# A change to a kernel

A Trainium2 kernel in Tile. Each change is traced through the code before it is run; then its result is given, and at the end why.

## The inputs

The reference program's inputs, by name, type and shape:

~~~text
L0_attn_u: float32 [2, 1024, 128]
L0_attn_W_in: float32 [772, 128]
L0_attn_conv_w: float32 [512, 4]
L0_attn_conv_b: float32 [512]
L0_attn_dt_bias: float32 [4]
L0_attn_A_log: float32 [4]
L0_attn_D: float32 [4]
L0_attn_norm_weight: float32 [256]
L0_attn_W_out: float32 [128, 256]
L0_ffn_w1: float32 [8, 128, 64]
L0_ffn_b1: float32 [8, 64]
L0_ffn_w2: float32 [8, 64, 128]
L0_ffn_b2: float32 [8, 128]
L0_ffn_centroids: float32 [8, 128]
L0_ffn_w_route: float32 [8, 128]
L1_attn_Wq: float32 [128, 128]
L1_attn_Wk: float32 [128, 128]
L1_attn_Wv: float32 [128, 128]
L1_attn_Wb: float32 [128]
L1_attn_ln_g: float32 [128]
L1_attn_ln_b: float32 [128]
L1_ffn_router_w: float32 [8, 128]
L1_ffn_experts_bias: float32 [8]
L1_ffn_w1: float32 [8, 128, 256]
L1_ffn_w3: float32 [8, 128, 256]
L1_ffn_w2: float32 [8, 256, 128]
L1_ffn_sw1: float32 [1, 128, 256]
L1_ffn_sw3: float32 [1, 128, 256]
L1_ffn_sw2: float32 [1, 256, 128]
L2_attn_ln_g: float32 [128]
L2_attn_ln_b: float32 [128]
L2_attn_w_qkv: float32 [128, 384]
L2_attn_b_qkv: float32 [384]
L2_attn_w_gate: float32 [128, 128]
L2_attn_b_gate: float32 [128]
L2_attn_w_proj: float32 [128, 128]
L2_attn_b_proj: float32 [128]
L2_ffn_norm1_w: float32 [128]
L2_ffn_Wq: float32 [128, 128]
L2_ffn_Wk: float32 [128, 32]
L2_ffn_Wv: float32 [128, 32]
L2_ffn_Wo: float32 [128, 128]
L2_ffn_norm2_w: float32 [128]
L2_ffn_router_w: float32 [128, 8]
L2_ffn_router_b: float32 [8]
L2_ffn_W1: float32 [8, 128, 512]
L2_ffn_b1: float32 [8, 512]
L2_ffn_W2: float32 [8, 128, 512]
L2_ffn_b2: float32 [8, 512]
L2_ffn_W3: float32 [8, 512, 128]
L2_ffn_b3: float32 [8, 128]
L3_attn_norm_w: float32 [128]
L3_attn_op_w: float32 [128, 128]
L3_attn_op_b: float32 [128]
L3_attn_f_in_w: float32 [514, 64]
L3_attn_f_conv_w: float32 [384, 4]
L3_attn_f_conv_b: float32 [384]
L3_attn_f_dt_bias: float32 [2]
L3_attn_f_A_log: float32 [2]
L3_attn_f_D: float32 [2]
L3_attn_f_gnorm_w: float32 [128]
L3_attn_f_outp_w: float32 [64, 128]
L3_attn_b_in_w: float32 [514, 64]
L3_attn_b_conv_w: float32 [384, 4]
L3_attn_b_conv_b: float32 [384]
L3_attn_b_dt_bias: float32 [2]
L3_attn_b_A_log: float32 [2]
L3_attn_b_D: float32 [2]
L3_attn_b_gnorm_w: float32 [128]
L3_attn_b_outp_w: float32 [64, 128]
L3_ffn_router_w: float32 [16, 128]
L3_ffn_router_bias: float32 [16]
L3_ffn_up_proj: float32 [16, 128, 64]
L3_ffn_gate_proj: float32 [16, 128, 64]
L3_ffn_down_proj: float32 [16, 64, 128]
L3_ffn_sh_gate: float32 [128, 128]
L3_ffn_sh_up: float32 [128, 128]
L3_ffn_sh_down: float32 [128, 128]
~~~

## The kernel

This version passes the check below. Parts that the changes do not touch are left out, as marked.

~~~python
from contextlib import ExitStack
import numpy as np
import concourse.bacc as bacc
import concourse.bass as bass
import concourse.tile as tile
from concourse import mybir
from concourse.bass_utils import run_bass_kernel_spmd
F32 = mybir.dt.float32
F32R = mybir.dt.float32r
I32 = mybir.dt.int32
AF = mybir.ActivationFunctionType
ALU = mybir.AluOpType
AX = mybir.AxisListType
PSUM = bass.MemoryType.PSUM
DRAM = bass.MemoryType.DRAM
P = 128
NB, SEQ = 2, 1024
T = NB * SEQ
NT = T // P
TPB = SEQ // P
G = 4
NG = NT // G
LATE = [b * NG // NB + n for n in range(NG // NB) for b in range(NB)]
BIG = 1e30
def blocks_of(rows, E):
    return (2 * T + E * (rows - 1)) // rows
MOST = max(r // P * blocks_of(r, E) for r, E in ((P, 8), (2 * P, 8), (P, 16)))
class Pack:
    def __init__(self):
        self.parts, self.at, self.n = [], {}, 0
    def add(self, name, a):
        a = np.asarray(a)
        rows, dims = a.shape[0], a.shape[1:]
        flat = np.zeros((P, int(np.prod(dims))), np.float32)
        flat[:rows] = a.reshape(rows, -1)
        self.at[name] = (rows, self.n, dims)
# ... lines 37 to 40 left out
class View:
    def __init__(self, t, pack):
        self.t, self.at = t, pack.at
    def __getitem__(self, name):
        rows, off, dims = self.at[name]
        n = int(np.prod(dims))
        ap = self.t[:rows, off : off + n]
# ... lines 48 to 126 left out
def pack_l2(i):
# ... lines 128 to 136 left out
    half = P // 2
    theta = f(1.0) / f(10000.0) ** (np.arange(half, dtype=f) / f(half))
    ang = np.arange(SEQ, dtype=f)[:, None] * theta[None, :].astype(f)
    ang = ang.astype(f).reshape(TPB, P, half).transpose(1, 0, 2)
# ... lines 141 to 173 left out
def pack_l3(i):
# ... lines 175 to 182 left out
    for d in "fb":
        k.add(d + "cb", per_channel(i[f"L3_attn_{d}_conv_b"], 3))
        for n in ("dt_bias", "A_log"):
            k.add(d + n, rows_to_all(i[f"L3_attn_{d}_{n}"]))
# ... lines 187 to 211 left out
class Kern:
    def __init__(self, tc, c):
        self.tc, self.nc, self.c = tc, tc.nc, c
        self.turn = 0
    def copy(self, out, in_):
        self.turn += 1
        if self.turn % 2:
            self.nc.scalar.copy(out, in_)
        else:
            self.nc.vector.tensor_copy(out, in_)
    def mm(self, out, lhsT, rhs, start=True, stop=True):
        self.nc.tensor.matmul(out, lhsT=lhsT, rhs=rhs, start=start, stop=stop)
    def to_feature_major(self, ps, src, dst, g):
        pt = ps.tile([P, G, P], F32, name="tp", tag="ps")
        for j in range(G):
            self.nc.tensor.transpose(pt[:, j, :], src(g * G + j), self.c["ident"])
        self.copy(dst[:, g * G * P : (g + 1) * G * P], pt.rearrange("p a b -> p (a b)"))
    def rsqrt(self, out, in_, mul, eps):
        nc = self.nc
# ... lines 231 to 237 stand in the diff
        for j in range(n):
# ... lines 239 to 252 stand in the diff
        if xs is not None:
            keep_rows(self, xs, xn, g)
        self.to_feature_major(ps, lambda i: xn[:, i, :], self.xT, g)
        self.mean_squares(self.ms[:, g * G : (g + 1) * G], mv, rs)
    def sumsq(self, pool, out, in_):
        junk = pool.tile([P, in_.free_size()], F32, name="junk", tag="junk", bufs=2)
        self.nc.scalar.activation(junk, in_, AF.Square, accum_out=out)
    def softplus(self, pool, out, x, shape):
        nc = self.nc
        t = lambda n: pool.tile(shape, F32, name="sp" + n, tag="sp" + n)
        e, s, s2, q = t("e"), t("s"), t("s2"), t("q")
        nc.vector.scalar_tensor_tensor(e, x, -1.0, x, ALU.mult, ALU.min)
        nc.scalar.activation(e, e, AF.Exp)
        nc.vector.tensor_scalar_add(s, e, 2.0)
        nc.vector.reciprocal(s, s)
        nc.vector.tensor_mul(s, s, e)
        nc.vector.tensor_mul(s2, s, s)
        nc.vector.tensor_scalar_mul(q, s2, 1.0 / 17.0)
        for k in (15, 13, 11, 9, 7, 5, 3):
            nc.vector.scalar_tensor_tensor(q, q, 1.0 / k, s2, ALU.add, ALU.mult)
        nc.vector.scalar_tensor_tensor(q, q, 1.0, s, ALU.add, ALU.mult)
        nc.vector.tensor_scalar_max(out, x, 0.0)
        nc.vector.scalar_tensor_tensor(out, q, 2.0, out, ALU.mult, ALU.add)
    def top2(self, pool, lg, E):
# ... lines 277 to 280 left out
        for n in range(2):
# ... lines 282 to 289 left out
            if n == 0:
                rest = pool.tile(big, F32, name="rrest", tag="rrest")
                nc.vector.scalar_tensor_tensor(rest, hot, -3e38, cur, ALU.mult, ALU.add)
# ... lines 293 to 304 left out
    def logits(self, pool, ps, xT, w, bias, E):
        pl = ps.tile([P, NT, E], F32, name="plg", tag="ps")
        for i in range(NT):
            self.mm(pl[:, i, :], xT[:, i * P : (i + 1) * P], w)
# ... lines 309 to 311 left out
    def add_scaled(self, acc, i, out, w):
        self.nc.vector.scalar_tensor_tensor(acc[:, i, :], out, w, acc[:, i, :], ALU.mult, ALU.add)
class StateSpace:
    def __init__(self, K, pool, ps, parts):
        self.K, self.pool, self.ps, self.parts = K, pool, ps, parts
        for k, m in enumerate(parts):
            m["state"], m["halo"], m["front"], m["key"] = {}, {}, {}, k
    def steps(self, dt):
        K, pool, ps, parts = self.K, self.pool, self.ps, self.parts
# ... lines 321 to 334 left out
        for k, m in enumerate(parts):
            na = tile(f"na{k}", [P, H])
            nc.scalar.activation(na, m["A_log"], AF.Exp)
            nc.vector.scalar_tensor_tensor(dA[:, k], dt[:, k], -1.0, na.unsqueeze(1).to_broadcast([P, NT, H]), ALU.mult, ALU.mult)
# ... lines 339 to 343 left out
    def stacked(self, units):
        K, ps = self.K, self.ps
        nc = K.nc
        W = G * P
        made = []
        for m, b, n in units:
            nx = m["H"] // 2
            tile = lambda name, shape, bufs=2: self.pool.tile(shape, F32, name="u" + name, tag="u" + name, bufs=bufs)
            xs, sz = tile("xs", [P, nx + 2, W]), tile("sz", [P, nx, W])
# ... lines 353 to 355 left out
            made.append((m, xs, sz, [X[:, b, l0 + near : l0 + near + W], X[:, b, l0 + far : l0 + far + W]]))
            m["front"][b, n] = xs, sz
        for k in range(nx + 2):
            for m, xs, sz, cols in made:
# ... lines 360 to 362 left out
                nc.scalar.activation(xs[:, k, :], px, AF.Silu, bias=m["cb"][:, k : k + 1])
        for k in range(nx):
            banks = []
            for m, xs, sz, cols in made:
# ... lines 367 to 369 left out
            for (m, xs, sz, cols), pz in zip(made, banks):
                nc.scalar.activation(sz[:, k, :], pz, AF.Silu)
    def front(self, units, busy=False):
        nc, K, ps = self.K.nc, self.K, self.ps
        pool = nc.vector if busy else nc.gpsimd
        W = G * P
        tl = lambda a, j: a[:, j * P : (j + 1) * P]
        made = []
        for m, b, n in units:
            nx = m["H"] // 2
            tile = lambda name, shape, bufs=2: self.pool.tile(shape, F32, name="u" + name, tag="u" + name, bufs=bufs)
            xr, xs, sz = tile("xr", [P, nx + 2, W + 3]), tile("xs", [P, nx + 2, W]), tile("sz", [P, nx, W])
# ... lines 382 to 386 left out
            made.append((m, xr, xs, sz, slice(self.start(m, b, n) * P, (self.start(m, b, n) + G) * P)))
            m["front"][b, n] = xs, sz
        for k in range(nx + 2):
            banks = []
            for m, xr, xs, sz, cols in made:
                banks.append(ps.tile([P, W], F32, name="px", tag="ps"))
                K.mm(banks[-1], tl(m["wx"], k), m["xT"][:, cols])
            for (m, xr, xs, sz, cols), px in zip(made, banks):
                base = 0 if m["back"] else 3
                nc.scalar.activation(xs[:, k, :], px, AF.Identity, bias=m["cb"][:, k : k + 1], scale=m["cw"][:, k, 3:4])
                K.copy(xr[:, k, base : base + W], px)
                for t in range(3):
                    at = 3 - t if m["back"] else t
                    nc.vector.scalar_tensor_tensor(xs[:, k, :], xr[:, k, at : at + W], m["cw"][:, k, t : t + 1], xs[:, k, :], ALU.mult, ALU.add)
                nc.scalar.activation(xs[:, k, :], xs[:, k, :], AF.Silu)
        for (m, b, n), (_, xr, _, _, _) in zip(units, made):
# ... lines 403 to 406 left out
        for k in range(nx):
            banks = []
            for m, xr, xs, sz, cols in made:
                banks.append(ps.tile([P, W], F32, name="pz", tag="ps"))
                K.mm(banks[-1], tl(m["wz"], k), m["xT"][:, cols])
            for (m, xr, xs, sz, cols), pz in zip(made, banks):
# ... lines 413 to 416 left out
    def unit(self, m, b, n, busy=False):
        K, ps = self.K, self.ps
# ... lines 419 to 423 left out
        xs, sz = m["front"].pop((b, n))
        four = [P, G, P]
        W = G * P
        tile = lambda name, shape, bufs=2: self.pool.tile(shape, F32, name="u" + name, tag="u" + name, bufs=bufs)
        bank = lambda name, shape=[P, W]: ps.tile(shape, F32, name=name, tag="ps")
# ... lines 429 to 449 left out
        for k in range(nx + 1):
            pt = bank("pt", four)
            for j in range(G):
                nc.tensor.transpose(pt[:, j, :], tl(xs[:, k, :], j), c["ident"])
# ... lines 454 to 459 left out
        for j in range(G):
            K.mm(pcb[:, j, :], tl(xs[:, nx, :], j), tl(xs[:, nx + 1, :], j))
# ... lines 462 to 469 left out
        for a, j in enumerate(order):
# ... lines 471 to 476 left out
            for k in range(nx):
# ... lines 478 to 480 left out
                for h in range(2):
                    half = slice(64 * h, 64 * h + 64)
                    nc.vector.scalar_tensor_tensor(new[:, k, half], state[:, k, half], m["dec"][:, i0 + j, 2 * k + h : 2 * k + h + 1], pst[:, k, half], ALU.mult, ALU.add)
# ... lines 484 to 488 left out
        for k in range(nx):
            py = bank("py")
            for j in range(G):
                for h in range(2):
                    half = slice(64 * h, 64 * h + 64)
                    K.mm(py[half, j * P : (j + 1) * P], xdt[:, k, j, half], E[:, j, 2 * k + h, :])
            nc.vector.scalar_tensor_tensor(y[:, k, :], xs[:, k, :], m["D"][:, k : k + 1], py, ALU.mult, ALU.add)
            live = [(j, st) for j, st in states if st is not None]
            pi = bank("pi")
            for j, st in live:
                K.mm(tl(pi, j), st[:, k, :], tl(xs[:, nx + 1, :], j))
            at = slice(min(j for j, _ in live) * P, (max(j for j, _ in live) + 1) * P)
            t = tile("t", [P, W])
            nc.vector.tensor_mul(t[:, at], pi[:, at], eA[:, k, at])
            pool.tensor_add(y[:, k, at], y[:, k, at], t[:, at])
            pool.tensor_mul(y[:, k, :], y[:, k, :], sz[:, k, :])
            nc.scalar.activation(sq[k], y[:, k, :], AF.Square)
        for j in range(G):
            for k in range(nx):
                K.mm(pss[:, j : j + 1], tl(sq[k], j), c["ones"][:, :1], k == 0, k == nx - 1)
        r = tile("r", [P, G])
        K.rsqrt(r, pss, 1.0 / (P * nx), 1e-5)
        po = bank("pyo", four)
        for j in range(G):
            for k in range(nx):
                K.mm(po[:, j, :], tl(y[:, k, :], j), m["wo"][:, k, :], k == 0, k == nx - 1)
        for j in range(G):
# ... lines 516 to 522 stand in the diff
        pf = es.enter_context(tc.tile_pool(name="f0", bufs=1))
        sa = es.enter_context(tc.tile_pool(name="sa0", bufs=5, space=PSUM))
        sf = es.enter_context(tc.tile_pool(name="sf0", bufs=3, space=PSUM))
        for g in range(NG):
            K.norm(g, sf)
        cs = pf.tile([8, 1], F32, name="cs")
        cn = pf.tile([8, P], F32, name="cn")
        nc.scalar.activation(cn, w["cent"], AF.Square, accum_out=cs)
        nc.scalar.activation(cs, cs, AF.Sqrt)
        nc.vector.tensor_scalar_max(cs, cs, 1e-12)
        nc.vector.reciprocal(cs, cs)
        nc.vector.tensor_scalar_mul(cn, w["cent"], cs)
        pcn = sf.tile([P, 8], F32, name="pcn", tag="ps")
        K.mm(pcn, cn, c["ident"][:8, :8])
        wr = pf.tile([P, 20], F32, name="wr")
        nc.vector.tensor_copy(wr[:, :8], pcn)
        nc.vector.tensor_copy(wr[:, 8:16], w["wr"])
        nc.vector.tensor_copy(wr[:, 16:], w["wdt"])
        pl = sf.tile([P, NT, 20], F32, name="pl", tag="ps")
        for i in range(NT):
            K.mm(pl[:, i, :], xT[:, i * P : (i + 1) * P], wr)
# ... lines 544 to 552 left out
        m = dict(H=4, back=False, xT=xT, wz=w["wz"], wx=w["wx"], cw=w["cw"], cb=w["cb"], dt_bias=w["dt_bias"], A_log=w["A_log"], D=w["D"], wo=wo, out=out)
# ... lines 554 to 558 left out
        nc.vector.tensor_scalar_mul(rn, K.ms, float(P))
# ... lines 560 to 566 left out
        (m1, _), (m2, _) = K.top2(pf, lg, 8)
# ... lines 568 to 585 left out
        nc.vector.scalar_tensor_tensor(b2, high.bitcast(F32), e["blow"], e["b2"], ALU.mult, ALU.add)
# ... lines 587 to 591 left out
        for g in LATE:
            pt = sf.tile([32, G, P], F32, name="pgt", tag="ps")
            for j in range(G):
                K.mm(pt[:, j, :], gates4[:, g * G + j, :], c["ident"])
            gT, high = (pf.tile([32, G, P], F32R, name=n, bufs=2) for n in ("gT", "gTh"))
            nc.scalar.copy(high, pt)
            nc.vector.scalar_tensor_tensor(gT, high.bitcast(F32), e["glow"], pt, ALU.mult, ALU.add)
            hT = pf.tile([P, 4, 512], F32, name="hT", bufs=2)
            for k in range(4):
                ph = sf.tile([P, 512], F32, name="ph", tag="ps")
                K.mm(ph, e["w1"][:, k * P : (k + 1) * P], xT[:, g * 512 : (g + 1) * 512])
                nc.scalar.activation(hT[:, k, :], ph, AF.Gelu, bias=e["b1"][:, k : k + 1])
                pg = sf.tile([P, 512], F32, name="pg", tag="ps")
                K.mm(pg, spread[:, k * P : (k + 1) * P], gT.rearrange("p a b -> p (a b)"))
                nc.vector.tensor_mul(hT[:, k, :], hT[:, k, :], pg)
            po = sf.tile([P, G, P], F32, name="po", tag="ps")
            for j in range(G):
                for k in range(4):
                    K.mm(po[:, j, :], hT[:, k, j * P : (j + 1) * P], e["w2"][:, k, :], k == 0, False)
                K.mm(po[:, j, :], gT[:, j, :], b2, False, True)
            acc = pf.tile([P, G, P], F32, name="acc", bufs=2)
# ... lines 613 to 619 stand in the diff
    with ExitStack() as es:
        pa = es.enter_context(tc.tile_pool(name="a1", bufs=1))
        pg = es.enter_context(tc.tile_pool(name="g1", bufs=1))
# ... lines 623 to 628 stand in the diff
            w12 = K.pair_softmax(pf, m1, m2)
        pe = es.enter_context(tc.tile_pool(name="e1", bufs=1))
        loaded = {}
        def load_rows(n0):
            loaded[n0] = pf.tile([P, 2, P], F32, name="xb", bufs=3)
            for n in range(n0, min(n0 + 2, d.n)):
                d.load(loaded[n0][:, n - n0, :], n)
        def block(n0):
            if n0 == 0:
                load_rows(0)
                load_rows(2)
            if n0 + 4 < d.n:
                load_rows(n0 + 4)
            pair = range(n0, min(n0 + 2, d.n))
            m = len(pair)
            xb = loaded.pop(n0)
            tw = []
            for n in pair:
                tw.append(pf.tile([P, 768], F32, name="tw", bufs=4))
                d.weights(tw[-1], n, inp["rows"])
            pt = sf.tile([P, 2, P], F32, name="pxb", tag="ps")[:, :m, :]
            for r in range(m):
                nc.tensor.transpose(pt[:, r, :], xb[:, r, :], c["ident"])
            xbT = pf.tile([P, 2, P], F32, name="xbT", bufs=2)[:, :m, :]
            K.copy(xbT, pt)
            pgt = sf.tile([P, 2, 2, P], F32, name="pgb", tag="ps")[:, :m]
            put = sf.tile([P, 2, 2, P], F32, name="pub", tag="ps")[:, :m]
            for r in range(m):
                for k in range(2):
                    K.mm(pgt[:, r, k, :], tw[r][:, k * P : (k + 1) * P], xbT[:, r, :])
                    K.mm(put[:, r, k, :], tw[r][:, 256 + k * P : 256 + (k + 1) * P], xbT[:, r, :])
            hb = pf.tile([P, 2, 2, P], F32, name="hb", bufs=2)[:, :m]
            sg = pf.tile([P, 2, 2, P], F32, name="sgb", bufs=2)[:, :m]
            nc.scalar.activation(sg, pgt, AF.Silu)
            nc.vector.tensor_mul(hb, sg, put)
            po = sf.tile([P, 2, P], F32, name="pob", tag="ps")[:, :m, :]
            for r in range(m):
                for k in range(2):
                    K.mm(po[:, r, :], hb[:, r, k, :], tw[r][:, 512 + k * P : 512 + (k + 1) * P], k == 0, k == 1)
            yb = pf.tile([P, 2, P], F32, name="yb", bufs=4)[:, :m, :]
            K.copy(yb, po)
            for r, n in enumerate(pair):
                d.store(yb[:, r, :], n)
# ... lines 672 to 674 left out
        nc.sync.dma_start(t13[:, 0, :], inp["sw1"][0])
        nc.sync.dma_start(t13[:, 1, :], inp["sw3"][0])
        nc.sync.dma_start(t2, inp["sw2"][0].rearrange("(k p) m -> p k m", p=P))
        def shared(g):
            rhs = xT[:, g * 512 : (g + 1) * 512]
            hT = pe.tile([P, 2, 512], F32, name="hT")
            for k in range(2):
                pgt = sf.tile([P, 512], F32, name="pgt", tag="ps")
                put = sf.tile([P, 512], F32, name="put", tag="ps")
# ... lines 684 to 688 left out
            po = sf.tile(four, F32, name="po", tag="ps")
# ... lines 690 to 696 left out
        def delta(g):
# ... lines 698 to 702 left out
            for j in range(G):
                i = g * G + j
                pk = sa.tile([P, 257], F32, name="pk", tag="ps")
                K.mm(pk, xT[:, i * P : (i + 1) * P], w["wkvb"])
# ... lines 707 to 720 left out
            K.mm(pq, w["wq"], xT[:, g * 512 : (g + 1) * 512])
            nc.scalar.mul(flat(grp(qT, g)), pq, float(P) ** -0.5)
            kT, kbT = tmp("kT"), tmp("kbT")
            for src, dst in ((kg, kT), (kb, kbT)):
                pt = sa.tile(four, F32, name="pkt", tag="ps")
                for j in range(G):
                    nc.tensor.transpose(pt[:, j, :], src[:, j, :], c["ident"])
# ... lines 728 to 789 left out
                K.mm(po, AT[:, i, :], u, t == 0, True)
                nc.scalar.copy(o[:, i, :], po)
                if t < TPB - 1:
                    psn = sa.tile([P, P], F32, name="pS", tag="ps")
                    K.mm(psn, kn[:, i, :], u)
                    Sn = pg.tile([P, P], F32, name="S", tag="S", bufs=4)
                    if t == 0:
                        nc.vector.tensor_copy(Sn, psn)
                    else:
                        nc.vector.tensor_add(Sn, S[b], psn)
                    S[b] = Sn
        def close(g):
            mv, rs = K.moments(pg, lambda j: o[:, g * G + j, :], G, 1e-5, "lo")
            for j in range(G):
                i = g * G + j
                nc.vector.tensor_scalar(o[:, i, :], o[:, i, :], mv[:, j, 0:1], rs[:, j : j + 1], ALU.subtract, ALU.mult)
            nc.gpsimd.tensor_mul(grp(o, g), grp(o, g), w["g"].unsqueeze(1).to_broadcast(four))
# ... lines 807 to 821 stand in the diff
            scan(t)
        for g in LATE[NB:]:
            close(g)
        for g in range(NG):
            shared(g)
# ... lines 827 to 832 stand in the diff
def layer2(K, x, xn, xT, w, inp):
    nc, tc, c = K.nc, K.tc, K.c
    four = [P, G, P]
    flat = lambda a: a.rearrange("p a b -> p (a b)")
    with ExitStack() as es:
        keep = es.enter_context(tc.tile_pool(name="k2", bufs=1))
        s = keep.tile([P, NT, P], F32, name="s")
        h = keep.tile([P, NT, P], F32, name="h")
        with ExitStack() as e1:
            pf = e1.enter_context(tc.tile_pool(name="f2", bufs=1))
            seqs = [Attention(K, pf, xn, w, h, b) for b in range(NB)]
            ms = K.ms
            with tc.tile_pool(name="sn2", bufs=8, space=PSUM) as sn, tc.tile_pool(name="p2", bufs=1) as pp:
                n1 = w["n1"].rearrange("p (f two) -> p f two", two=2)
                turn = {}
                for n, a in (("cos", 0), ("sin", 0), ("cos", 1), ("sin", 1)):
                    turn[n, a] = pp.tile([P, TPB, 64], F32, name=f"{n}{a}")
                    nc.gpsimd.tensor_mul(turn[n, a], w[n], n1[:, :, a].unsqueeze(1).to_broadcast([P, TPB, 64]))
                for a in seqs:
                    a.prepare(pp, sn, ms, turn)
            pl = e1.enter_context(tc.tile_pool(name="l2", bufs=1))
            for a in seqs:
                a.loop = pl
            with tc.manual_schedule(engines={mybir.EngineType.PE}):
                with ExitStack() as e3:
                    sm = e3.enter_context(tc.tile_pool(name="sm2", bufs=3, space=PSUM))
                    sc = e3.enter_context(tc.tile_pool(name="sc2", bufs=2, space=PSUM))
                    so = e3.enter_context(tc.tile_pool(name="so2", bufs=1, space=PSUM))
                    softmax_attention(K, pf, sm, sc, so, seqs)
        with ExitStack() as e2:
            pa = e2.enter_context(tc.tile_pool(name="a2", bufs=1))
            pf = e2.enter_context(tc.tile_pool(name="m2", bufs=1))
            sa = e2.enter_context(tc.tile_pool(name="sa2", bufs=3, space=PSUM))
            sf = e2.enter_context(tc.tile_pool(name="sf2", bufs=5, space=PSUM))
            hT = pf.tile([P, T], F32, name="hnT")
            rs = pf.tile([P, NT], F32, name="rs")
            hn = pf.tile([P, NT, P], F32, name="hn")
            for g in range(NG):
                for i in range(g * G, g * G + G):
                    K.sumsq(pf, rs[:, i : i + 1], h[:, i, :])
                K.rsqrt(rs[:, g * G : (g + 1) * G], rs[:, g * G : (g + 1) * G], 1.0 / P, 1e-6)
                for i in range(g * G, g * G + G):
                    nc.vector.scalar_tensor_tensor(hn[:, i, :], h[:, i, :], rs[:, i : i + 1], w["n2"], ALU.mult, ALU.mult)
                keep_rows(K, inp["lists"][0], hn, g)
                K.to_feature_major(sf, lambda i: hn[:, i, :], hT, g)
            with tc.tile_pool(name="r2", bufs=1) as pr:
                (m1, h1), (m2, h2) = K.top2(pr, K.logits(pr, sf, hT, w["wr"], w["br"], 8), 8)
# ... lines 880 to 887 stand in the diff
                loaded[n] = pf.tile([P, 2, P], F32, name="xb", bufs=3)
                for r in range(2):
                    d.load(loaded[n][:, r, :], 2 * n + r)
            for n in range(d.n):
                for m in range(0 if n == 0 else n + 2, min(n + 3, d.n)):
                    load_rows(m)
                for _ in range(turns.count(n)):
                    next(linear)
                t = pf.tile([P, inp["rows"].shape[2]], F32, name="tw", bufs=3)
                d.weights(t, n, inp["rows"])
                xb = loaded.pop(n)
                pt = sf.tile([P, 2, P], F32, name="pxb", tag="ps")
                for r in range(2):
                    nc.tensor.transpose(pt[:, r, :], xb[:, r, :], c["ident"])
                xbT = pf.tile([P, 2 * P], F32, name="xbT", bufs=2)
                K.copy(xbT, flat(pt))
                hh = pe.tile([P, 4, 2 * P], F32, name="hh", bufs=2)
                for k0 in (0, 2):
                    p1 = sf.tile([P, 2, 2 * P], F32, name="p1", tag="ps")
                    p2 = sf.tile([P, 2, 2 * P], F32, name="p2", tag="ps")
                    for k in (k0, k0 + 1):
                        K.mm(p1[:, k - k0, :], t[:, k * P : (k + 1) * P], xbT)
                        K.mm(p2[:, k - k0, :], t[:, 512 + k * P : 512 + (k + 1) * P], xbT)
                        sg = pf.tile([P, 2 * P], F32, name="sg", bufs=2)
                        nc.scalar.activation(sg, p1[:, k - k0, :], AF.Silu, bias=t[:, 1536 + k : 1537 + k])
                        nc.vector.scalar_tensor_tensor(hh[:, k, :], p2[:, k - k0, :], t[:, 1540 + k : 1541 + k], sg, ALU.add, ALU.mult)
                po = sf.tile([P, 2, P], F32, name="po", tag="ps")
                for r in range(2):
                    for k in range(4):
                        K.mm(po[:, r, :], hh[:, k, r * P : (r + 1) * P], t[:, 1024 + k * P : 1024 + (k + 1) * P], k == 0, k == 3)
                yb = pf.tile([P, 2, P], F32, name="yb", bufs=3)
# ... lines 919 to 924 stand in the diff
                nc.vector.tensor_mul(grp(h, g), grp(h, g), grp(s, g))
                nc.vector.tensor_add(grp(x, g), grp(x, g), grp(h, g))
                K.norm(g, sf, inp["lists"][0])
class Dispatch:
    def __init__(self, K, keep, pool, ps, h1, h2, E, R, lists):
        self.K, self.n, self.R, self.E = K, blocks_of(R, E), R, E
        self.xs, self.ys = lists
        self.out = []
        nc, tc, c = K.nc, K.tc, K.c
        big = [P, NT, E]
        flat = lambda a: a.rearrange("p a b -> p (a b)")
        tile = lambda n, shape, dt=F32: pool.tile(shape, dt, name="d" + n, tag="d" + n)
        lt, ones, both = tile("lt", [P, P], F32R), tile("on", [P, P], F32R), tile("bo", big, F32R)
        nc.vector.tensor_copy(lt, c["lt"])
        nc.vector.tensor_copy(ones, c["ones"])
        nc.vector.tensor_add(both, h1, h2)
# ... lines 941 to 969 left out
        nc.vector.scalar_tensor_tensor(place, first.unsqueeze(1).to_broadcast(big), float(R), place, ALU.mult, ALU.add)
# ... lines 971 to 975 left out
        whole = tile("wh", [P, 2 * NT], I32)
        nc.vector.tensor_copy(whole, flat(at))
        digits = []
        for n, (op, by) in (("hi", (ALU.logical_shift_right, 7)), ("lo", (ALU.bitwise_and, P - 1))):
            part, as_f = tile(n + "i", [P, 2 * NT], I32), tile(n, [P, 2 * NT])
# ... lines 981 to 983 left out
        rows = self.n * (R // P)
        wide = rows + rows % 2
# ... lines 986 to 997 left out
        self.to, self.of_token = (keep.tile([P, wide], I32, name=n) for n in ("dto", "dfrom"))
        nc.vector.tensor_scalar_add(self.to, pi, float(2 * T))
# ... lines 1000 to 1005 left out
        self.of = keep.tile([P, self.n], I32, name="dof")
        nc.vector.tensor_scalar_min(self.of, ex, float(E - 1))
    def load(self, dst, n):
        self.K.nc.gpsimd.indirect_dma_start(dst, None, self.xs, bass.IndirectOffsetOnAxis(self.of_token[:, n : n + 1], 0))
    def weights(self, dst, n, rows):
        nc = self.K.nc
        e = nc.values_load(self.of[0:1, n : n + 1], engines=[mybir.EngineType.SP], min_val=0, max_val=self.E - 1, skip_runtime_bounds_check_because="a count of experts, at most E - 1")
        nc.sync.dma_start(dst, rows[bass.ds(e, 1)].rearrange("e p m -> p (e m)"))
    def store(self, src, n):
        d = self.K.nc.gpsimd.indirect_dma_start(self.ys, bass.IndirectOffsetOnAxis(self.to[:, n : n + 1], 0), src, None, bounds_check=2 * T - 1, oob_is_err=False)
# ... lines 1016 to 1018 left out
    def fetch(self, pool, acc, g, weights):
        nc, tc = self.K.nc, self.K.tc
        slots = self.ys.rearrange("(k i p) d -> p k i d", k=2, p=P)
        for k, wk in enumerate(weights):
            y = pool.tile([P, G, P], F32, name="yt", tag="yt", bufs=4)
            d = nc.sync.dma_start(y, slots[:, k, g * G : (g + 1) * G, :])
            for q in self.out:
                tc.add_manual_dep(d.ins, q.ins.name, mybir.DependencyInfo(mybir.DependencyClass.Sync, mybir.DependencyReason.DATA), reason="slots of any block")
# ... lines 1027 to 1029 left out
def keep_rows(K, xs, src, g):
    K.nc.sync.dma_start(xs.rearrange("(i p) d -> p i d", p=P)[:, g * G : (g + 1) * G, :], grp(src, g))
def linear_attention(K, pa, sa, xT, ms, w, s):
# ... lines 1033 to 1037 left out
    K.rsqrt(r2, ms, 1.0, 1e-5)
# ... lines 1039 to 1044 left out
    for g in range(NG):
# ... lines 1046 to 1049 left out
        for j in range(G):
            i = g * G + j
            pq = sa.tile([P, 512], F32, name="pqg", tag="ps")
            K.mm(pq, xT[:, i * P : (i + 1) * P], wq)
            nc.vector.tensor_add(qg[:, j, 384:], pq[:, 384:], bq[:, 384:])
            nc.vector.scalar_tensor_tensor(qg[:, j, :384], pq[:, :384], r2[:, i : i + 1], bq[:, :384], ALU.mult, ALU.add)
            nc.scalar.activation(sig[:, j, :], qg[:, j, 384:], AF.Sigmoid, accum_out=gsum[:, j : j + 1])
        kvs.memset(qg[:, :, 384:400], 1.0)
        nc.vector.tensor_scalar(gsum, gsum, 1.0 / P, 1e-5, ALU.mult, ALU.add)
        nc.vector.reciprocal(gsum, gsum)
        qk, e = two("qk", [P, G, 256], 2), two("e", [P, G, 256])
        for j in range(G):
            nc.vector.scalar_tensor_tensor(qk[:, j, :].rearrange("p (a b) -> p a b", b=P), qg[:, j, :256].rearrange("p (a b) -> p a b", b=P), gsum[:, j : j + 1], sig[:, j, :].unsqueeze(1).to_broadcast([P, 2, P]), ALU.mult, ALU.mult)
# ... lines 1063 to 1114 left out
        nc.vector.tensor_add(grp(s, g), pp, w["bp"].unsqueeze(1).to_broadcast(four))
        yield
class Attention:
    def __init__(self, K, pf, xn, w, h, b):
        self.K, self.pf, self.xn, self.w, self.h, self.b = K, pf, xn, w, h, b
        self.mT, self.ao = {}, {}
    def parts(self, pp, dst, src, low):
        high = pp.tile([P, 512], F32R, name="high", tag="high", bufs=2)
        self.K.nc.scalar.copy(high, src)
        self.K.nc.vector.scalar_tensor_tensor(dst, high.bitcast(F32), low, src, ALU.mult, ALU.add)
    def prepare(self, pp, sc, ms, turn):
        K, pf, xn, w, b = self.K, self.pf, self.xn, self.w, self.b
        nc, c = K.nc, K.c
        four = [P, G, P]
        xrT = pp.tile([P, SEQ], F32, name="xrT", bufs=2)
        rs = pp.tile([P, TPB], F32, name="ars", bufs=2)
# ... lines 1131 to 1137 stand in the diff
            pair = xw.rearrange("p t (f two) -> p t f two", two=2)
            xe, xo = pair[:, :, :, 0], pair[:, :, :, 1]
            at = slice(g * G, g * G + G)
            cose, sine, coso, sino = (turn[n, a][:, at, :] for a in range(2) for n in ("cos", "sin"))
            xr = pp.tile(four, F32, name="xr", bufs=2)
            t2 = pp.tile([P, G, 64], F32, name="t2", bufs=2)
            t3 = pp.tile([P, G, 64], F32, name="t3", bufs=2)
            nc.gpsimd.tensor_mul(xr[:, :, :64], xe, cose)
            nc.gpsimd.tensor_mul(t2, xo, sino)
            nc.gpsimd.tensor_sub(xr[:, :, :64], xr[:, :, :64], t2)
            nc.gpsimd.tensor_mul(xr[:, :, 64:], xe, sine)
            nc.gpsimd.tensor_mul(t3, xo, coso)
            nc.gpsimd.tensor_add(xr[:, :, 64:], xr[:, :, 64:], t3)
            K.to_feature_major(sc, lambda i: xr[:, i % G, :], xrT, g)
        self.qT = qT = pf.tile([P, 4, SEQ], F32R, name="qT", bufs=2)
        self.kT = kT = pf.tile([P, SEQ], F32R, name="kT", bufs=2)
# ... lines 1154 to 1177 left out
    def maxima(self, sb, shared, sm):
        K, pf, qT, kT = self.K, self.pf, self.qT, self.kT
# ... lines 1180 to 1184 left out
        starts = sorted({a for a, *_ in banks})
        mx = pf.tile([P, len(starts), 4, 4], F32, name=f"mx{len(starts)}", bufs=3)
        def bank(a, m, j, k, g, masked):
# ... lines 1188 to 1191 left out
            def scores():
                if not masked:
                    tile.append(sm.tile([P, 512], F32, name="pm", tag="pm"))
                rows = slice(32 * g, 32 * g + 32)
                for jj in range(k):
                    K.mm(tile[0][:, jj * m : (jj + 1) * m], qT[rows, j + jj, now], kT[rows, a : a + m], not masked, jj == k - 1 or not masked)
# ... lines 1198 to 1200 left out
        def largest():
# ... lines 1202 to 1209 left out
            nc.vector.scalar_tensor_tensor(m[:, :, :, 1], top, -1.0, m[:, :, :, 0].bitcast(F32), ALU.mult, ALU.subtract)
# ... lines 1211 to 1217 left out
    def weights(self, sb, tb, shared, sc):
        K, qT, kT = self.K, self.qT, self.kT
        scale = float(np.float32(1.0) / np.sqrt(np.float32(8.0)))
        now = slice(sb * P, (sb + 1) * P)
        pair = [P, 2, 4, P]
        psc = [sc.tile(pair, F32, name="psc", tag="ps") for _ in range(2)]
        bank = lambda g: psc[g // 2][:, g % 2]
        rows = lambda g: slice(32 * g, 32 * g + 32)
# ... lines 1226 to 1229 left out
        for g in range(4):
            K.mm(bank(g), kT[rows(g), tb * P : (tb + 1) * P], qT[rows(g), :, now], tb < sb, False)
        for g in range(4):
            K.mm(bank(g), shared["ones"][rows(g), :], self.mT[sb][rows(g), :, :], False, True)
        self.pr = []
        for ps in psc:
            pr = self.loop.tile(pair, F32, name="pr", bufs=4)
# ... lines 1237 to 1246 left out
    def close(self, sb, sm):
        K, pf, w = self.K, self.pf, self.w
# ... lines 1249 to 1264 left out
        def third():
            ph = sm.tile([P, P], F32, name="pho", tag="pm")
            K.mm(ph, aT, w["wo"])
            nc.vector.tensor_add(self.h[:, i, :], ph, self.xn[:, i, :])
        return first, second, third
def softmax_attention(K, pf, sm, sc, so, seqs):
# ... lines 1271 to 1280 left out
    tiles = [(b, sb) for b in range(NB) for sb in range(TPB)]
    steps = [(b, sb, tb) for b, sb in tiles for tb in range(sb + 1)]
    first = [steps.index((b, sb, 0)) for b, sb in tiles]
    plan = []
    for n, (b, sb) in enumerate(tiles):
# ... lines 1286 to 1288 left out
    def take(kind, s, most):
# ... lines 1290 to 1295 left out
        while len(out) < min(want, most):
            p = next(p for p in plan if p[kind])
# ... lines 1298 to 1310 left out
    def whole(units):
        for full, _ in units:
            if full:
                full()
    def rows(units):
        live = [r() for _, r in units]
        while live:
            live = [r for r in live if next(r, r) is not r]
# ... lines 1319 to 1326 left out
    def phase(units):
        for a in range(0, len(units), 3):
            whole(units[a : a + 3])
            rows(units[a : a + 3])
# ... lines 1331 to 1336 left out
    for s, (b, sb, tb) in enumerate(steps):
        A = seqs[b]
        before = take("masked", s, 3)
        after = take("plain", s, 6)
# ... lines 1341 to 1343 left out
        after = after[:3]
# ... lines 1345 to 1348 left out
        next(w)
        rows(before)
        next(w, None)
        rows(after[:3])
        rows(after[3:])
# ... lines 1354 to 1364 left out
class Weights3:
    def __init__(self, K, pool, ps, w, w3):
        nc = K.nc
        self.x = []
        for dr in "fb":
            wst = w3[dr + "cw"]
            nc.gpsimd.tensor_mul(wst, wst, w3[dr + "wx"].unsqueeze(1).to_broadcast([P, 2, 384]))
            nc.vector.tensor_scalar_mul(wst, wst, w3[dr + "n"])
            self.x.append(wst)
        self.z = pool.tile([P, P], F32, name="wzn")
        nc.vector.tensor_scalar_mul(self.z, w["wz"], w["nw"])
        self.r = pool.tile([P, 20], F32, name="wrn")
        nc.vector.tensor_copy(self.r[:, :16], w["wr"])
        nc.vector.tensor_scalar_mul(self.r[:, 16:], w["wdt"], w["nw"])
        self.o = []
        for n, dr in enumerate("fb"):
            rows = slice(64 * n, 64 * n + 64)
            pw = ps.tile([P, P], F32, name="pwo", tag="ps")
            K.mm(pw, w["outp"][rows, :], w["opT"][rows, :])
            self.o.append(pool.tile([P, 1, P], F32, name=dr + "wo"))
            nc.vector.tensor_scalar_mul(self.o[n][:, 0, :], pw, w[dr + "nw"])
def layer3(K, x, xn, xT, w, inp, out):
    nc, tc, c = K.nc, K.tc, K.c
    four = [P, G, P]
    with ExitStack() as es:
        pa = es.enter_context(tc.tile_pool(name="a3", bufs=1))
        pf = es.enter_context(tc.tile_pool(name="f3", bufs=1))
        sa = es.enter_context(tc.tile_pool(name="sa3", bufs=4, space=PSUM))
        sf = es.enter_context(tc.tile_pool(name="sf3", bufs=4, space=PSUM))
        made = inp["made"]()
        X = [pa.tile([P, NB, SEQ + 2], F32, name=f"X{d}") for d in "fb"]
        nc.gpsimd.memset(X[0][:, :, :3], 0.0)
        nc.gpsimd.memset(X[1][:, :, SEQ - 1 :], 0.0)
        rs = pa.tile([P, NT], F32, name="ars")
        pl = sf.tile([P, NT, 20], F32, name="plg", tag="ps")
        t3 = tc.tile_pool(name="t3", bufs=1)
# ... lines 1401 to 1407 stand in the diff
                nc.scalar.activation(xw[:, j, :P], xn[:, i, :], AF.Copy, scale=rs[:, i : i + 1])
            nc.gpsimd.tensor_copy(xw[:, :, P:], xw[:, :, :64])
            b, l0 = g * G // TPB, g * G % TPB * P
            for swap in range(2):
                pt = sa.tile(four, F32, name="tpx", tag="ps")
                for j in range(G):
                    nc.tensor.transpose(pt[:, j, :], xw[:, j, 64 * swap : 64 * swap + P], c["ident"])
                pt = pt.rearrange("p a b -> p (a b)")
                up, down = pt[:64], pt[64:]
                if swap:
                    m = min(512, SEQ - 1 - l0)
                    K.copy(X[0][64:, b, l0 + 3 : l0 + 3 + m], down[:, :m])
                    m = 0 if l0 else 1
                    K.copy(X[1][:64, b, l0 + m - 1 : l0 + 511], up[:, m:])
                else:
                    K.copy(X[0][:64, b, l0 + 2 : l0 + 514], up)
                    K.copy(X[1][64:, b, l0 : l0 + 512], down)
            for i in range(g * G, g * G + G):
                K.mm(pl[:, i, :], xT[:, i * P : (i + 1) * P], made.r)
        t3.__exit__(None, None, None)
        with tc.tile_pool(name="r3", bufs=1) as pr:
# ... lines 1429 to 1431 left out
            nc.vector.tensor_mul(pdt, pl[:, :, 16:], rs.unsqueeze(2).to_broadcast([P, NT, 4]))
            (m1, h1), (m2, h2) = K.top2(pr, lg, 16)
            d = Dispatch(K, pf, pr, sf, h1, h2, 16, P, inp["lists"])
            w12 = K.pair_softmax(pf, m1, m2)
        pe = es.enter_context(tc.tile_pool(name="e3", bufs=1))
        s0 = pa.tile([P, NT, P], F32, name="s")
        for g in range(NG):
            nc.gpsimd.tensor_add(grp(s0, g), grp(xn, g), w["opb"].unsqueeze(1).to_broadcast(four))
        def gated(i, po, r):
            nc.vector.scalar_tensor_tensor(s0[:, i, :], po, r, s0[:, i, :], ALU.mult, ALU.add)
        parts = []
        for n, dr in enumerate("fb"):
            parts.append(dict(H=2, back=n == 1, X=X[n], wz=made.z, wx=made.x[n], cb=w[dr + "cb"], dt_bias=w[dr + "dt_bias"], A_log=w[dr + "A_log"], D=w[dr + "D"], wo=made.o[n], out=gated))
# ... lines 1445 to 1451 left out
        def load_rows(n0):
            loaded[n0] = pf.tile(four, F32, name="xb", bufs=2)
            for n in range(n0, min(n0 + 4, d.n)):
                d.load(loaded[n0][:, n - n0, :], n)
        load_rows(0)
        for n0 in range(0, d.n, 4):
            part = range(n0, min(n0 + 4, d.n))
            m = len(part)
            if n0 + 4 < d.n:
                load_rows(n0 + 4)
            xb = loaded.pop(n0)
            tw = pf.tile([P, 4, 256], F32, name="tw", bufs=3)
            for n in part:
                d.weights(tw[:, n - n0, :], n, inp["rows"])
            pt = sf.tile(four, F32, name="pxb", tag="ps")[:, :m, :]
# ... lines 1467 to 1470 left out
            pg = sf.tile(four, F32, name="pgb", tag="ps")[:, :m, :]
# ... lines 1472 to 1477 left out
            pt = sf.tile([64, 4, P], F32, name="phb", tag="ps")[:, :m, :]
# ... lines 1479 to 1482 left out
            po = sf.tile(four, F32, name="pob", tag="ps")[:, :m, :]
# ... lines 1484 to 1490 left out
        for g in range(NG):
            rhs = xT[:, g * 512 : (g + 1) * 512]
            pgt = sf.tile([P, 512], F32, name="pgt", tag="ps")
            put = sf.tile([P, 512], F32, name="put", tag="ps")
# ... lines 1495 to 1500 left out
            po = sf.tile(four, F32, name="psh", tag="ps")
# ... lines 1502 to 1514 left out
def build(tc, io, packs):
    nc = tc.nc
    with ExitStack() as ctx:
        pool = ctx.enter_context(tc.tile_pool(name="const", bufs=1))
        x = pool.tile([P, NT, P], F32, name="x")
        src = io["x"].rearrange("b (t p) d -> p (b t) d", p=P)
        for g in range(NG):
            nc.sync.dma_start(grp(x, g), src[:, g * G : (g + 1) * G, :])
        xn = pool.tile([P, NT, P], F32, name="xn")
        xT = pool.tile([P, T], F32, name="xT")
        def load(into, n, by=nc.scalar):
            t = into.tile([P, packs[n].n], F32, name="w_" + n)
            by.dma_start(t, io[n])
            return View(t, packs[n])
        K = Kern(tc, load(pool, "c"))
        K.x, K.xn, K.xT, K.small = x, xn, xT, pool
        K.ms = pool.tile([P, NT], F32, name="ms")
        dram = ctx.enter_context(tc.tile_pool(name="lists", bufs=1, space=DRAM))
        lists = {n: dram.tile([rows, P], F32, name=n) for n, rows in (("xs", T), ("ys", 2 * T))}
        views = {}
# ... lines 1535 to 1552 stand in the diff
    packs = {"c": const_pack(), "l0": pack_l0(i), "e0": pack_e0(i), "l1": pack_l1(i), "l2": pack_l2(i), "l3": pack_l3(i), "x3": pack_x3(i)}
    arrays = {n: k.array() for n, k in packs.items()}
    arrays.update(rows1=rows_l1(i), rows2=rows_l2(i), rows3=rows_l3(i))
    arrays["x"] = np.ascontiguousarray(i["L0_attn_u"])
    for n in ("sw1", "sw3", "sw2"):
        arrays[n] = np.ascontiguousarray(i["L1_ffn_" + n])
    nc = bacc.Bacc("TRN2", target_bir_lowering=False, num_devices=1)
    io = {n: nc.dram_tensor(f"in_{n}", a.shape, F32, kind="ExternalInput").ap() for n, a in arrays.items()}
    io["out"] = nc.dram_tensor("out", (NB, SEQ, P), F32, kind="ExternalOutput").ap()
    with tile.TileContext(nc) as tc:
        build(tc, io, packs)
    r = run_bass_kernel_spmd(nc, [{f"in_{n}": a for n, a in arrays.items()}], core_ids=[0])
    return r.results[0]["out"]
~~~

## The check

Each version is built for the chip and then run in the instruction-level simulator with its race detector on. The run must end, and the outputs must be finite and agree with the reference within bounds. A version can fail by a data race, a semaphore race, a deadlock, NaN or inf, wrong values, a read of memory that it has not written, or a refusal by the build. The simulator fills memory that was never written with NaN and refuses most reads of bytes that still belong to an earlier tile. Tile gives a tile its slot at its first write; tiles of one tag take their slots in the order in which the code first writes them, while other ready work may be reordered; a deadlock over slots is found when the kernel is built.

## Change 1, to the kernel above

~~~diff
--- before.py
+++ after.py
@@ -231,7 +231,23 @@
         nc.vector.tensor_scalar(out, in_, mul, eps, ALU.mult, ALU.add)
         nc.scalar.activation(out, out, AF.Sqrt)
         nc.vector.reciprocal(out, out)
-    def moments(self, pool, src, n, eps, tag):
+    def rsqrt_pool(self, out, in_, eps):
+        p = self.nc.gpsimd
+        n = in_.free_size()
+        tile = lambda name, dt=F32: self.small.tile([P, n], dt, name=name, tag=f"{name}{n}", bufs=2)
+        v, h, t, y = tile("rqv"), tile("rqh"), tile("rqt"), tile("rqy", I32)
+        p.tensor_scalar_add(v, in_, eps)
+        p.tensor_copy(h, v.bitcast(I32))
+        p.tensor_scalar(h, h, -0.5, float(0x5F3759DF), ALU.mult, ALU.add)
+        p.tensor_copy(y, h)
+        y = y.bitcast(F32)
+        for _ in range(3):
+            p.tensor_mul(t, y, y)
+            p.tensor_mul(t, t, v)
+            p.tensor_scalar(t, t, -0.5, 1.5, ALU.mult, ALU.add)
+            p.tensor_mul(out, y, t)
+            y = out
+    def moments(self, pool, src, n, eps, tag, quiet=False):
         nc = self.nc
         mv = pool.tile([P, n, 2], F32, name=tag + "mv", tag=tag + "mv", bufs=2)
         rs = pool.tile([P, n], F32, name=tag + "rs", tag=tag + "rs", bufs=2)
@@ -239,14 +255,17 @@
             st = pool.tile([P, 6], F32, name=tag + "st", tag=tag + "st", bufs=4)
             nc.vector.bn_stats(st, src(j))
             nc.vector.bn_aggr(mv[:, j, :], st)
-        self.rsqrt(rs, mv[:, :, 1], 1.0, eps)
+        if quiet:
+            self.rsqrt_pool(rs, mv[:, :, 1], eps)
+        else:
+            self.rsqrt(rs, mv[:, :, 1], 1.0, eps)
         return mv, rs
     def mean_squares(self, out, mv, rs):
-        self.nc.vector.tensor_mul(out, mv[:, :, 1], rs)
-        self.nc.vector.tensor_mul(out, out, rs)
+        self.nc.gpsimd.tensor_mul(out, mv[:, :, 1], rs)
+        self.nc.gpsimd.tensor_mul(out, out, rs)
     def norm(self, g, ps, xs=None):
         x, xn = self.x, self.xn
-        mv, rs = self.moments(self.small, lambda j: x[:, g * G + j, :], G, 1e-5, "ln")
+        mv, rs = self.moments(self.small, lambda j: x[:, g * G + j, :], G, 1e-5, "ln", quiet=True)
         for j in range(G):
             i = g * G + j
             self.nc.vector.tensor_scalar(xn[:, i, :], x[:, i, :], mv[:, j, 0:1], rs[:, j : j + 1], ALU.subtract, ALU.mult)
@@ -516,7 +535,7 @@
             m["out"](i0 + j, po[:, j, :], r[:, j : j + 1])
 def grp(a, g):
     return a[:, g * G : (g + 1) * G, :]
-def layer0(K, x, xn, xT, w, e, xs):
+def layer0(K, x, xn, xT, w, e):
     nc, tc, c = K.nc, K.tc, K.c
     with ExitStack() as es:
         pa = es.enter_context(tc.tile_pool(name="a0", bufs=1))
@@ -613,7 +632,6 @@
             nc.scalar.activation(acc, po, AF.Silu)
             nc.vector.tensor_mul(grp(s, g), grp(s, g), acc)
             nc.vector.tensor_add(grp(x, g), grp(x, g), grp(s, g))
-            K.norm(g, sf, xs)
 def layer1(K, x, xn, xT, w, inp):
     nc, tc, c = K.nc, K.tc, K.c
     four = [P, G, P]
@@ -623,6 +641,8 @@
         pf = es.enter_context(tc.tile_pool(name="f1", bufs=1))
         sa = es.enter_context(tc.tile_pool(name="sa1", bufs=4, space=PSUM))
         sf = es.enter_context(tc.tile_pool(name="sf1", bufs=4, space=PSUM))
+        for g in LATE:
+            K.norm(g, sf, inp["lists"][0])
         with tc.tile_pool(name="r1", bufs=1) as pr:
             (m1, h1), (m2, h2) = K.top2(pr, K.logits(pr, sf, xT, w["wr"], w["br"], 8), 8)
             d = Dispatch(K, pf, pr, sf, h1, h2, 8, P, inp["lists"])
@@ -807,15 +827,12 @@
             nc.gpsimd.tensor_add(grp(o, g), grp(o, g), w["b"].unsqueeze(1).to_broadcast(four))
         for g in LATE[:NB]:
             delta(g)
-        half = 20
-        for n0 in range(0, half, 2):
+        for n0 in range(0, d.n, 2):
             block(n0)
         for t in range(G):
             scan(t)
         for g in LATE[NB:]:
             delta(g)
-        for n0 in range(half, d.n, 2):
-            block(n0)
         for g in LATE[:NB]:
             close(g)
         for t in range(G, TPB):
@@ -827,6 +844,7 @@
         for g in LATE:
             d.fetch(pe, acc, g, w12)
             nc.scalar.activation(grp(acc, g), grp(acc, g), AF.Silu)
+        for g in LATE:
             nc.vector.tensor_mul(grp(acc, g), grp(acc, g), grp(o, g))
             nc.vector.tensor_add(grp(x, g), grp(x, g), grp(acc, g))
             K.norm(g, sf)
@@ -880,8 +898,8 @@
                 d = Dispatch(K, pf, pr, sf, h1, h2, 8, 2 * P, inp["lists"])
                 w12 = K.pair_softmax(pf, m1, m2)
             pe = e2.enter_context(tc.tile_pool(name="e2", bufs=1))
+            inp["load"]()
             linear = linear_attention(K, pa, sa, xT, ms, w, s)
-            inp["next"](sf)
             turns = [0, 0, d.n // 2, d.n - 1]
             loaded = {}
             def load_rows(n):
@@ -919,6 +937,7 @@
                 nc.vector.tensor_add(yb, po, t[:, 1544:].unsqueeze(1).to_broadcast([P, 2, P]))
                 for r in range(2):
                     d.store(yb[:, r, :], 2 * n + r)
+            inp["next"](sf)
             for g in range(NG):
                 d.fetch(pe, h, g, w12)
                 nc.scalar.activation(grp(h, g), grp(h, g), AF.Silu)
@@ -1131,7 +1150,7 @@
         for g in range(TPB // G):
             tiles = range(b * TPB + g * G, b * TPB + g * G + G)
             gr = rs[:, g * G : (g + 1) * G]
-            K.rsqrt(gr, ms[:, tiles.start : tiles.stop], 1.0, 1e-6)
+            K.rsqrt_pool(gr, ms[:, tiles.start : tiles.stop], 1e-6)
             xw = pp.tile(four, F32, name="xw", bufs=2)
             for j, i in enumerate(tiles):
                 nc.scalar.activation(xw[:, j, :], xn[:, i, :], AF.Copy, scale=gr[:, j : j + 1])
@@ -1401,7 +1420,7 @@
         tmp = t3.__enter__()
         for g in range(NG):
             gr = rs[:, g * G : (g + 1) * G]
-            K.rsqrt(gr, K.ms[:, g * G : (g + 1) * G], 1.0, 1e-5)
+            K.rsqrt_pool(gr, K.ms[:, g * G : (g + 1) * G], 1e-5)
             xw = tmp.tile([P, G, 192], F32, name="xw", bufs=2)
             for j in range(G):
                 i = g * G + j
@@ -1535,18 +1554,20 @@
         with tc.tile_pool(name="const0", bufs=1) as pool0:
             w0 = load(pool0, "l0")
             e0 = load(pool0, "e0")
-            layer0(K, x, xn, xT, w0, e0, lists["xs"])
+            layer0(K, x, xn, xT, w0, e0)
         later = ctx.enter_context(tc.tile_pool(name="const3", bufs=1))
         views["l3"] = load(later, "l3")
         pair = lists["xs"], lists["ys"]
         made = {}
-        def ahead(ps):
-            p3 = ctx.enter_context(tc.tile_pool(name="x3", bufs=1, side="right"))
-            made[3] = Weights3(K, p3, ps, views["l3"], load(p3, "x3", nc.sync))
+        def load3():
+            made["pool"] = ctx.enter_context(tc.tile_pool(name="x3", bufs=1, side="right"))
+            made["x3"] = load(made["pool"], "x3", nc.sync)
+        def make3(ps):
+            made[3] = Weights3(K, made["pool"], ps, views["l3"], made["x3"])
         with tc.tile_pool(name="const2", bufs=1) as pool0:
             views.update((n, load(pool0, n)) for n in ("l1", "l2"))
             layer1(K, x, xn, xT, views["l1"], {"rows": io["rows1"], "lists": pair, **{n: io[n] for n in ("sw1", "sw3", "sw2")}})
-            layer2(K, x, xn, xT, views["l2"], {"rows": io["rows2"], "lists": pair, "next": ahead})
+            layer2(K, x, xn, xT, views["l2"], {"rows": io["rows2"], "lists": pair, "load": load3, "next": make3})
         layer3(K, x, xn, xT, views["l3"], {"made": lambda: made[3], "rows": io["rows3"], "lists": pair}, io["out"].rearrange("b (t p) d -> p (b t) d", p=P))
 def kernel(**inputs):
     i = {n: np.asarray(a) for n, a in inputs.items()}
~~~

### Trace

1. Hunks, in order.
- `rsqrt_pool` is new: a GpSimd inverse square root with tags `rqv4`, `rqh4`, `rqt4`, `rqy4` in `self.small`, `bufs=2`.
- `moments` gains `quiet`; `mean_squares` moves to GpSimd; `norm` passes `quiet=True`.
- `layer0` loses `xs` and its closing `K.norm(g, sf, xs)`; `layer1` opens with that norm over `LATE`, in pool `sf1`, writing DRAM list `xs`.
- `layer1` runs every `block` before the first scans; the last loop splits in two.
- `layer2` calls `inp["load"]()` before making `linear`, and `inp["next"](sf)` after the expert loop.
- `Attention.prepare` and `layer3` call `rsqrt_pool`.
- `build` splits `ahead` into `load3` and `make3`.

2. Operands of `rsqrt_pool`. In `moments`, `in_` is `mv[:, :, 1]`, [128, 4] with a step of two floats, and `out` is `rs`, [128, 4]. In `prepare` and `layer3` both are four-column slices. `n = in_.free_size()` is 4 in each case, so all the scratch shapes match. Could an operand be in PSUM, which GpSimd cannot touch by the Trainium skill's PSUM page? `mv` and `rs` come from `self.small`, `K.ms` from the const pool, and both `rs` tiles named `ars` from SBUF pools. None is in PSUM. `K.rsqrt(r, pss, ...)` in `unit` does read PSUM, and it keeps the old function.

3. Arithmetic, for v near 1. `p.tensor_copy(h, v.bitcast(I32))` turns 0x3F800000 into about 1.065e9 as a float. The next line gives 1.597e9 - 0.533e9 = 1.065e9, which is below 2^31, so the copy to `rqy` (I32) fits. Float rounding at this size is up to 64 units of the bit pattern, about 1e-5 of the value, small beside the guess's own 3.4 percent error. Newton goes 3.4e-2, about 1.7e-3, about 5e-6, then below fp32 resolution. Three trips suffice. For v = 1e-5 the bits are still a positive integer near 9.3e8, and the guess scales the same way. No negative or zero v arises, because a variance or mean square plus eps is positive. Finite and accurate.

4. Aliasing in the loop. Trip 1 reads `y` as the bitcast guess and writes `out`. Trip 2 has `y = out`: `t` is formed from `out`, then `p.tensor_mul(out, y, t)` overwrites it at the same addresses element by element. Trip 3 repeats that. `out` is written before it is read. Does `in_` alias `out`? `mv` against `rs`, and `ms` against `rs`: no.

5. Are GpSimd instructions ordered against each other? The Trainium skill's GPSIMD page warns that a core starts instruction N+1 while others finish N. Each operand here stays on the same partitions, so each core reads what it wrote itself; Tile also tracks the read-after-write between these tiles. ScalarE's `scale=gr[:, j : j + 1]` and VectorE's `rs[:, j : j + 1]` are cross-engine reads of tracked tiles, which get a semaphore. Closed.

6. Slots for `rq*`. Each call writes v, h, t, y once each in the same order; call k+2 needs call k's slots, last read by call k's Newton chain, and that chain waits on nothing from a later call. No cycle. Growth is eight slots of 16 bytes, padded.

7. `mean_squares` on GpSimd: `out` is a slice of `K.ms`. First product, then in place times `rs`; readers (`rn`, `r2`, `prepare`, `layer3`) read the tracked tile `K.ms`. Closed.

8. Moved norm. Who writes `xn`, `xT` and `xs` before their first use in layer 1? `for g in LATE: K.norm(g, sf, inp["lists"][0])` with `LATE = [0, 2, 1, 3]` covers all four groups, before `K.logits(pr, sf, xT, ...)` and before any `d.load`. `inp["lists"]` is `pair`, whose item 0 is `lists["xs"]`: the same DRAM tile as before. `x` is complete from the last `tensor_add` of layer 0. `tp` takes one bank of `sf1`'s four, released by its copy. Whether `xs` is named in the omitted lines of `layer0` cannot be seen; the printed use is only the removed norm.

9. Blocks. `blocks_of(128, 8)` = (4096 + 1016) // 128 = 39. Trip 0 loads 0, 2, 4; trip 2 loads 6 into the slot of 0, whose transposes were issued in trip 0; trip 20 loads 24, with 20, 22, 24 live in three slots; trip 34 loads 38; trips 36 and 38 load nothing. Trip 38 has `m = 1`, reads only row 0, which was loaded. `pxb`, `pgb`, `pub`, `pob` begin and end inside a block, so putting blocks 20 to 38 before `scan(0)` cannot hold a slot that a scan must free. `delta`, `scan` and `close` keep their order relative to each other.

10. Split tail loop. `d.fetch(pe, acc, g, w12)` and Silu for four groups, two `yt` tiles each. With 4 slots, groups three and four take slots of groups one and two, provided the omitted combining lines read them inside `fetch`. Ahead of its `K.norm`, the second loop reads only `grp(acc, g)`, `o`, `x`, all group slices of long-lived tensors. Every block has stored before `fetch` collects `self.out`: all 39 calls precede it.

11. Layer 2. `linear_attention` contains `yield`, so making `linear` runs no body; `load3` thus opens pool `x3` at the same point of the stack as `ahead` did, after `pe`. `made["x3"]` is set by `load3` before `make3` reads it; `make3` runs after the loop and before `e2` closes, so `sf` is still open for `pwo`. Does `linear` need `K.ms` intact? `K.rsqrt(r2, ms, ...)` runs at its first `next`, at n = 0, before the closing norms rewrite it. `Weights3`, made once, scales `cw` in place; `made[3]` exists when `layer3` calls `inp["made"]()`.

12. DRAM reuse. Layer 2's `keep_rows` rewrites `xs` after layer 1's loads in program order, as tracked accesses of one DRAM tile. `ys` stores of layer 2 follow layer 1's fetches, which feed the `x` that layer 2 starts from. The omitted lines after `store` and `fetch` are not judged; the order of loads, stores and fetches within each dispatch is kept.

13. Weighing. No step led to a failure. The riskiest new access is the GpSimd bit trick through `rqy`, closed by `p.tensor_copy(y, h)` with h below 2^31 and three Newton trips. Next is the moved norm, closed by the loop over all of `LATE` ahead of `K.logits`. The remaining doubt is the builder's acceptance of the GpSimd forms and the omitted lines. The forecast is a pass.

Verdict before the run: it passes the check (chance of passing: 86 in 100).

### Result

The version passed the check.

## Why change 1 passed

A near version produced NaN or inf:

~~~text
NonfiniteError: xs_70 has 16384 nan elements, 100% of the runs that the gather moves
~~~

From that version to this one:

~~~diff
--- before.py
+++ after.py
@@ -266,5 +266,5 @@
     def norm(self, g, ps, xs=None):
         x, xn = self.x, self.xn
-        mv, rs = self.moments(self.small, lambda j: x[:, g * G + j, :], G, 1e-5, "ln")
+        mv, rs = self.moments(self.small, lambda j: x[:, g * G + j, :], G, 1e-5, "ln", quiet=True)
         for j in range(G):
             i = g * G + j
@@ -642,4 +642,6 @@
         sa = es.enter_context(tc.tile_pool(name="sa1", bufs=4, space=PSUM))
         sf = es.enter_context(tc.tile_pool(name="sf1", bufs=4, space=PSUM))
+        for g in LATE:
+            K.norm(g, sf, inp["lists"][0])
         with tc.tile_pool(name="r1", bufs=1) as pr:
             (m1, h1), (m2, h2) = K.top2(pr, K.logits(pr, sf, xT, w["wr"], w["br"], 8), 8)
~~~

The easiest place to break was the removal of `K.norm(g, sf, xs)` from the end of `layer0`. In that call `norm` runs `keep_rows(self, xs, xn, g)`, which fills the DRAM list `xs`; layer 1 then gathers rows from that list through `d.load`, an `indirect_dma_start` on `self.xs`.

What keeps it right is the new pair of lines at the head of `layer1`, `for g in LATE:` and `K.norm(g, sf, inp["lists"][0])`. `LATE` is [0, 2, 1, 3], so all four groups are written, and `pair = lists["xs"], lists["ys"]` makes item 0 the list that the gather reads. The same loop renews `xn` and `xT` before `K.logits(pr, sf, xT, ...)`.

The near version lacks that loop. Its message, "xs_70 has 16384 nan elements, 100% of the runs that the gather moves", fits: 16384 is 128 rows of 128 floats, one whole gather of a list never written, which the simulator fills with NaN. The other differing line, `quiet=True`, only chooses which inverse square root `norm` uses and cannot leave the list unwritten.

The GpSimd inverse square root is sound as well: `h` is about 1.065e9 for v near 1, fits I32, and three Newton trips follow.

The trace in hindsight. Step 8 decided it: it asked who writes `xn`, `xT` and `xs` before layer 1 reads them, and closed on the loop over `LATE`. The near version's message confirms that loop as the line that matters.

Step 13 ranked the moved norm only second, behind the bit trick.

Step 6 is false, in its wording: a call writes `h` twice and `t` nine times, and it first writes `y` before `t`. Its conclusion needs only one tile of each tag per call, last read inside that call, and that holds. Recounted: 39 blocks, from 5112 // 128; 1.597e9 - 0.533e9 gives about 1.065e9, to rounding.

Step 8 noted that other uses of `xs` in `layer0` might stand in left-out lines, step 10 assumed the combining lines inside `fetch`, and step 12 left the lines after `store` and `fetch` unjudged. The pass settles for the simulator that the builder accepts the GpSimd forms and that those lines do no harm; nothing was run on a chip.

To carry over. When a call that also fills a DRAM list is moved between layers, check that the new call covers every group and writes the same list before the first gather from it.
